# A change to a kernel

A Trainium2 kernel in raw Bass. Each change is traced through the code before it is run; then its result is given, and at the end why.

## The inputs

From the reference program:

~~~python
kernel_name = 'mk_gnn_ffn_d4_gnn_r32_f2af26'
~~~

The reference program's inputs, by name, type and shape:

~~~text
x: float32 [625, 256]
src: int32 [10000]
dst: int32 [10000]
edge_attr_128: float32 [10000, 128]
edge_attr_18: float32 [10000, 18]
edge_attr_256: float32 [10000, 256]
edge_attr_54: float32 [10000, 54]
L0_gnn_w_f1a: float32 [54, 64]
L0_gnn_w_f1b: float32 [64, 256]
L0_gnn_w_f2a: float32 [18, 64]
L0_gnn_w_f2b: float32 [64, 256]
L0_gnn_c1_wl: float32 [256, 256]
L0_gnn_c1_bl: float32 [256]
L0_gnn_c1_wr: float32 [256, 256]
L0_gnn_c2_wl: float32 [256, 256]
L0_gnn_c2_bl: float32 [256]
L0_gnn_c2_wr: float32 [256, 256]
L0_gnn_lin1_w: float32 [256, 256]
L0_gnn_lin1_b: float32 [256]
L0_gnn_lin2_w: float32 [256, 256]
L0_gnn_lin2_b: float32 [256]
L0_gnn_cat_w: float32 [512, 256]
L0_gnn_cat_b: float32 [256]
L0_gnn_gn_w: float32 [256]
L0_gnn_gn_b: float32 [256]
L0_gnn_gn_ms: float32 [256]
L0_ffn_Wr: float32 [256, 8]
L0_ffn_br: float32 [8]
L0_ffn_W1: float32 [8, 256, 512]
L0_ffn_b1: float32 [8, 512]
L0_ffn_W2: float32 [8, 512, 256]
L0_ffn_b2: float32 [8, 256]
L0_ffn_gamma: float32 [256]
L0_ffn_beta: float32 [256]
L1_gnn_Wn: float32 [256, 256]
L1_gnn_bn: float32 [256]
L1_gnn_We: float32 [256, 128]
L1_gnn_be: float32 [256]
L1_gnn_attn: float32 [1, 1, 256]
L1_ffn_Wr: float32 [256, 8]
L1_ffn_br: float32 [8]
L1_ffn_W1: float32 [8, 256, 256]
L1_ffn_b1: float32 [8, 256]
L1_ffn_g1: float32 [8, 256]
L1_ffn_be1: float32 [8, 256]
L1_ffn_m1: float32 [8, 256]
L1_ffn_v1: float32 [8, 256]
L1_ffn_W2: float32 [8, 256, 256]
L1_ffn_b2: float32 [8, 256]
L1_ffn_g2: float32 [8, 256]
L1_ffn_be2: float32 [8, 256]
L1_ffn_m2: float32 [8, 256]
L1_ffn_v2: float32 [8, 256]
L1_ffn_Wo: float32 [8, 256, 256]
L1_ffn_bo: float32 [8, 256]
L2_gnn_W1: float32 [256, 128]
L2_gnn_b1: float32 [128]
L2_gnn_g1: float32 [128]
L2_gnn_be1: float32 [128]
L2_gnn_W2: float32 [128, 64]
L2_gnn_b2: float32 [64]
L2_gnn_g2: float32 [64]
L2_gnn_be2: float32 [64]
L2_gnn_Wfc: float32 [448, 256]
L2_gnn_bfc: float32 [256]
L2_ffn_gate_w: float32 [256, 16]
L2_ffn_gate_b: float32 [16]
L2_ffn_w1: float32 [16, 256, 512]
L2_ffn_b1: float32 [16, 512]
L2_ffn_w2: float32 [16, 512, 256]
L2_ffn_b2: float32 [16, 256]
L2_ffn_gamma: float32 [256]
L2_ffn_beta: float32 [256]
L3_gnn_W_l: float32 [256, 256]
L3_gnn_b_l: float32 [256]
L3_gnn_W_r: float32 [256, 256]
L3_gnn_ln_gamma: float32 [256]
L3_gnn_ln_beta: float32 [256]
L3_ffn_W_fx: float32 [256, 512]
L3_ffn_b_fx: float32 [512]
L3_ffn_W_x: float32 [256, 512]
L3_ffn_b_x: float32 [512]
L3_ffn_W_slice: float32 [64, 64]
L3_ffn_b_slice: float32 [64]
L3_ffn_W_q: float32 [64, 64]
L3_ffn_W_k: float32 [64, 64]
L3_ffn_W_v: float32 [64, 64]
L3_ffn_W_out: float32 [512, 256]
L3_ffn_b_out: float32 [256]
L3_ffn_temperature: float32 [1, 8, 1, 1]
~~~

## The kernel

This version passes the check below. Parts that the changes do not touch are left out, as marked.

~~~python
from contextlib import ExitStack
import numpy as np
import concourse.bass as bass
from concourse import mybir
F32 = mybir.dt.float32
BF16 = mybir.dt.bfloat16
F16 = mybir.dt.float16
I32 = mybir.dt.int32
ALU = mybir.AluOpType
ACT = mybir.ActivationFunctionType
AX = mybir.AxisListType
N, C, E = 625, 256, 10000
P, KC = 128, C // 128
# ... lines 14 to 47 left out
    def do(self, ins, sem=None):
        self(ins, sem)
        self.settle()
class Memory:
    def __init__(self, nc, ctx):
        def sb(name, shape, dt=F32):
            return ctx.enter_context(nc.sbuf_tensor(name, shape, dt))
# ... lines 55 to 69 left out
        self.srci = sb("srci", [TP, ET], I32)
        self.dsti = sb("dsti", [TP, ET], I32)
# ... lines 72 to 81 left out
        self.end_rows = nc.dram_tensor("end_rows", (3, ET, TP), F16, kind="Internal").ap()
        self.words = sb("words", [1, NQ // 2], I32)
# ... lines 84 to 90 left out
class Stage:
# ... lines 92 to 103 left out
    def sb(self, name, shape, dt=F32):
        return self.ctx.enter_context(self.nc.sbuf_tensor(f"{self.name}_{name}", shape, dt))
    def credit(self, eng, *names):
        for name in names:
            eng.nop(nofuse=True).then_inc(self.sem(name), 1)
# ... lines 109 to 136 left out
def setup(nc, m, A):
    with ExitStack() as ctx:
        st = Stage(nc, ctx, "setup")
        ramp = st.sb("ramp", [P, 640], I32)
        pint = st.sb("pint", [P, 1], I32)
        block = ctx.enter_context(nc.Block())
        @block.sync
        def _(sp):
            sp.dma_start(m.x[:, :, :], A["x"].rearrange("(t p) c -> p t c", p=TP)).then_inc(st.sem("loads"), 16)
            sp.dma_start(m.cols[:, :], A["cols"]).then_inc(st.sem("loads"), 16)
            sp.dma_start(m.rows[:, :], A["rows"][None, :].to_broadcast([P, NROW])).then_inc(st.sem("loads"), 16)
# ... lines 148 to 169 left out
def l0_gnn(nc, m, A):
    names = ["c1_wl", "c1_wr", "c2_wl", "c2_wr", "lin1_w", "lin2_w"]
    with ExitStack() as ctx:
# ... lines 173 to 176 left out
        table = nc.dram_tensor("l0_nodes", (N, C), F32, kind="Internal").ap()
# ... lines 178 to 181 left out
        with ExitStack() as inner:
            sb = Stage(nc, inner, "l0e").sb
            idx = sb("idx", [TP, 8], I32)
# ... lines 185 to 194 left out
            def _(sp):
# ... lines 196 to 198 left out
                sp.dma_start(table.rearrange("(t p) c -> p t c", p=TP), m.xn[:, :, :]).then_inc(s("table"), 16)
                with sp.Fori(0, NQ // 2) as i:
                    for h in range(2):
                        sp.wait_ge(s(f"feat_used{h}"), i + 1)
                        sp.dma_start(feat[h][:, :], A["featT"][:, bass.ds(i * 1000 + h * 500, 500)])\
                            .then_inc(s(f"feat{h}"), 16)
                        sp.wait_ge(s(f"quad_used{h}"), i + 1)
                        sp.dma_start(gate[h][:, :, :], gate_d[bass.ds(i * 2 + h, 1)].rearrange("q p u c -> (q p) u c"))\
# ... lines 207 to 209 left out
            def _(pool):
                steps = Steps(pool, s("pool"))
                norm_pool(nc, m, pool, st, steps)
                pool.wait_ge(s("table"), 16)
                with pool.Fori(0, NQ // 2) as i:
                    for h in range(2):
                        pool.wait_ge(s(f"quad_used{h}"), i + 1)
                        pool.nop(nofuse=True)
                        nc.gpsimd.tensor_copy(idx[:, 4 * h:4 * h + 4], m.srci[:, bass.ds(i * 8 + 4 * h, 4)])\
                            .then_inc(s("idx"), 1)
                        pool.wait_ge(s("idx"), i * 2 + (h + 1))
                        pool.nop(nofuse=True)
                        for u in range(4):
                            pool.indirect_dma_start(
                                out=xg[h][:, u, :], out_offset=None, in_=table,
                                in_offset=bass.IndirectOffsetOnAxis(ap=idx[:, 4 * h + u:4 * h + u + 1], axis=0),
# ... lines 226 to 235 left out
            def _(dve):
# ... lines 237 to 239 left out
                with dve.Fori(0, NQ // 2) as i:
                    word = word_of(dve, m, i)
                    for h in range(2):
                        dve.wait_ge(s(f"msg_used{h}"), i + 1)
                        for t in range(NT):
                            with dve.If(has(word, h, t)):
                                nc.vector.tensor_tensor(oh[h][:, :, t * TP:(t + 1) * TP],
                                                        m.iota16[0:TP, t * TP:(t + 1) * TP].unsqueeze(1).to_broadcast([TP, 4, TP]),
                                                        m.dst16[:, bass.ds(i * 8 + 4 * h, 4)].unsqueeze(2).to_broadcast([TP, 4, TP]),
# ... lines 249 to 412 left out
def l0_ffn(nc, m, A):
    NE, F, FK = 8, 512, 4
    ROWLEN = 2052
    CAPACITY = float(int(np.ceil(N * 1.25 / NE)))
    with ExitStack() as ctx:
        st = Stage(nc, ctx, "l0f")
        s, sb = st.sem, st.sb
# ... lines 420 to 430 left out
        row_idx = sb("row_idx", [P, 2], I32)
# ... lines 432 to 441 left out
        def _(pool):
            steps = Steps(pool, s("pool"))
            norm_pool(nc, m, pool, st, steps)
            for j in range(2):
                pool.wait_ge(s("chosen"), j + 1)
                pool.indirect_dma_start(out=expert[j][:, :], out_offset=None, in_=A["l0f_experts"],
                                        in_offset=bass.IndirectOffsetOnAxis(ap=row_idx[:, j:j + 1], axis=0))\
# ... lines 449 to 472 left out
        def _(dve):
# ... lines 474 to 476 left out
            steps.do(nc.vector.tensor_reduce(xsum[:, :], m.xnT[:, :, :], AX.X, ALU.add))
# ... lines 478 to 481 left out
            def softmax_top(n, logits):
                steps.do(nc.vector.tensor_reduce(c[:, 2:3], logits, AX.X, ALU.max))
# ... lines 484 to 498 left out
            for j in range(2):
                steps.do(nc.vector.tensor_reduce(c[:, 4 + j:5 + j], left, AX.X, ALU.max))
                steps.do(nc.vector.tensor_scalar(r[:, 10, :], left, c[:, 4 + j:5 + j], -1000.0, ALU.is_equal, ALU.mult))
                steps.do(nc.vector.tensor_tensor(r[:, 10, :], r[:, 10, :], m.iota[:, 0:NE], ALU.add))
                steps.do(nc.vector.tensor_reduce(c[:, 6 + j:7 + j], r[:, 10, :], AX.X, ALU.min))
# ... lines 504 to 578 left out
def word_of(eng, m, i):
    return eng.value_load(m.words[0:1, bass.ds(i, 1)], min_val=0, max_val=1023)
def has(word, h, t):
    return (word & (1 << (NT * h + t))) > 0
def edges(nc, m, A):
    with ExitStack() as ctx:
        st = Stage(nc, ctx, "edg")
        s, sb = st.sem, st.sb
# ... lines 587 to 607 left out
        def _(sp):
# ... lines 609 to 613 left out
            sp.dma_start(srow[:, :], m.end_rows[0].rearrange("t p -> (t p)")[None, :].to_broadcast([TP, E])).then_inc(s("srow"), 16)
            with sp.Fori(0, NQ // 2) as i:
                for h in range(2):
                    sp.wait_ge(s(f"ea_used{h}"), i + 1)
                    sp.dma_start(ea[h][:, :, :], ea_d[bass.ds(i * 2 + h, 1)].rearrange("q p u c -> (q p) u c"))\
                        .then_inc(s(f"ea{h}"), 16)
        @block.gpsimd
        def _(pool):
            st.credit(pool, "ea_used0", "ea_used1")
            pool.wait_ge(s("vrow"), 2)
            with pool.Fori(0, NQ // 2) as i:
                for h in range(2):
                    pool.wait_ge(s(f"ea{h}"), (i + 1) * 16)
                    pool.wait_ge(s(f"prod_used{h}"), i + 1)
                    nc.gpsimd.tensor_tensor(prod[h][:, :, :], ea[h][:, :, :],
                                            vrow[:, :].unsqueeze(1).to_broadcast([TP, 4, P]), ALU.mult)\
# ... lines 630 to 647 left out
        def _(dve):
# ... lines 649 to 652 left out
            for j, (n, ends) in enumerate((("src", m.src), ("dst", m.dst))):
# ... lines 654 to 657 left out
                steps.do(nc.vector.tensor_reduce(place[:, j, :], above[:, 1:NT, :].rearrange("p t e -> p e t"), AX.X, ALU.add))
                steps.do(nc.vector.scalar_tensor_tensor(place[:, j, :], place[:, j, :], -float(TP), ends[:, :], ALU.mult, ALU.add),
                         s("places"))
            steps(nc.vector.tensor_reduce(per_quad[:, :, :].rearrange("p q t -> p t q"),
                                          m.inside["dst"][:, :, :].rearrange("p t (q u) -> p t q u", u=4), AX.X, ALU.add), s("per_group"))
# ... lines 663 to 667 left out
            steps.do(nc.vector.tensor_tensor(bits[:, :, :], bits[:, :, :],
                                             power[:, :].unsqueeze(1).to_broadcast([1, NQ // 2, 2 * NT]), ALU.mult))
            with nc.allow_low_precision("sums of powers of two under 1024"):
                steps(nc.vector.tensor_reduce(m.words[:, :], bits[:, :, :], AX.X, ALU.add), s("tables"))
# ... lines 672 to 675 left out
            dve.wait_ge(s("tables"), 1)
            with dve.Fori(0, NQ // 2) as i:
                word = word_of(dve, m, i)
                for h in range(2):
                    dve.wait_ge(s(f"oh_used{h}"), i + 1)
                    for u in range(4):
                        nc.vector.tensor_scalar(ohs[h][:, u, :], m.iota16[0:TP, 0:N], m.src[:, bass.ds(i * 8 + (4 * h + u), 1)],
                                                None, ALU.is_equal).then_inc(s("ohs"), 1)
                    for t in range(NT):
                        with dve.If(has(word, h, t)):
                            nc.vector.tensor_tensor(ohd[h][:, :, t * TP:(t + 1) * TP],
                                                    m.iota16[0:TP, t * TP:(t + 1) * TP].unsqueeze(1).to_broadcast([TP, 4, TP]),
                                                    m.dst16[:, bass.ds(i * 8 + 4 * h, 4)].unsqueeze(2).to_broadcast([TP, 4, TP]),
                                                    ALU.is_equal)
                    dve.wait_ge(s(f"ea_used{h}"), i + 2)
                    nc.vector.tensor_reduce(m.score_e[:, bass.ds(i * 8 + 4 * h, 4)], prod[h][:, :, :], AX.X, ALU.add)\
# ... lines 692 to 695 left out
        def _(pe):
# ... lines 697 to 715 left out
            pe.wait_ge(s("tables"), 1)
# ... lines 717 to 741 left out
def l1_gnn(nc, m, A):
# ... lines 743 to 745 left out
    with ExitStack() as ctx:
        st = Stage(nc, ctx, "l1g")
        s, sb = st.sem, st.sb
        arow_d = nc.dram_tensor("l1_scores", (ET, TP), F32, kind="Internal").ap()
        table = nc.dram_tensor("l1_nodes", (N, C), F32, kind="Internal").ap()
# ... lines 751 to 763 left out
        idx = sb("idx", [TP, 8], I32)
# ... lines 765 to 779 left out
        def _(sp):
            sp.dma_start(wnT[:, :, :], A["wnT"].rearrange("p (k n) -> p k n", k=KC)).then_inc(s("w"), 16)
            row = lambda n: m.end_rows[n].rearrange("t p -> (t p)")[None, :].to_broadcast([TP, E])
            sp.wait_ge(s("hs"), NT)
            sp.dma_start(table.rearrange("(t p) c -> p t c", p=TP), hs[:, :, :]).then_inc(s("table"), 16)
# ... lines 785 to 790 left out
            with sp.Fori(0, E // (5 * CH)) as i:
                for h in range(5):
                    sp.wait_ge(s(f"max_done{h}"), i + 1)
                    sp.dma_start(arow[h],
                                 arow_d.rearrange("t p -> (t p)")[bass.ds(i * (5 * CH) + h * CH, CH)][None, :].to_broadcast([TP, CH]))\
                        .then_inc(s(f"arow{h}"), 16)
        @block.gpsimd
        def _(pool):
            steps = Steps(pool, s("pool"))
            norm_pool(nc, m, pool, st, steps)
            pool.wait_ge(s("table"), 16)
            with pool.Fori(0, NQ // 2) as i:
                for h in range(2):
                    pool.wait_ge(s(f"kept{h}"), i + 1)
                    pool.nop(nofuse=True)
                    nc.gpsimd.tensor_copy(idx[:, 4 * h:4 * h + 4], m.srci[:, bass.ds(i * 8 + 4 * h, 4)]).then_inc(s("idx"), 1)
                    pool.wait_ge(s("idx"), i * 2 + (h + 1))
                    pool.nop(nofuse=True)
                    for u in range(4):
                        pool.indirect_dma_start(
                            out=hg[h][:, u, :], out_offset=None, in_=table,
                            in_offset=bass.IndirectOffsetOnAxis(ap=idx[:, 4 * h + u:4 * h + u + 1], axis=0),
                        ).then_inc(s(f"hg{h}"), 16)
        @block.scalar
        def _(act):
# ... lines 816 to 822 left out
            def keep(first, last):
                with act.Fori(first, last) as i:
                    for h in range(2):
                        act.wait_ge(s(f"hg{h}"), (i + 1) * 64)
                        act.nop(nofuse=True)
                        nc.scalar.activation(G[:, bass.ds(i * 8 + 4 * h, 4), 0:C], hg[h][:, :, :], ACT.Copy)\
# ... lines 829 to 834 left out
        def _(dve):
# ... lines 836 to 847 left out
            def picked(n, bank, turn):
# ... lines 849 to 851 left out
                steps.do(nc.vector.tensor_tensor(sel[n].rearrange("p e (j t) -> p e j t", t=NT), values,
                                                 m.inside[n][:, :, :].rearrange("p t e -> p e t").unsqueeze(2).to_broadcast([TP, ET, 3, NT]),
                                                 ALU.mult))
                steps.do(nc.vector.tensor_reduce(got[:, :], sel[n], AX.X, ALU.add))
# ... lines 856 to 867 left out
            with dve.Fori(0, E // (5 * CH)) as i:
                for h in range(5):
                    word = word_of(dve, m, i * 5 + h)
                    dve.wait_ge(s(f"arow{h}"), (i + 1) * 16)
                    for t in range(NT):
                        edges_of_t = (word & ((1 << t) | (1 << (NT + t)))) > 0
                        with dve.If(edges_of_t) as branch:
                            nc.vector.tensor_scalar(off[:, :], drow[:, bass.ds(i * (5 * CH) + h * CH, CH)], dcol[:, t:t + 1],
                                                    -BIG, ALU.not_equal, ALU.mult).then_inc(s("off"), 1)
                            dve.wait_ge(s("off"), i * (10 * NT) + (2 * (h * NT + t) + 1))
                            dve.nop(nofuse=True)
# ... lines 879 to 881 left out
                            dve.nop(nofuse=True)
                        with dve.Else():
                            dve.nop(nofuse=True).then_inc(s("off"), 2)
# ... lines 885 to 890 left out
            with dve.Fori(0, NQ // 2) as i:
                word = word_of(dve, m, i)
                for h in range(2):
                    dve.wait_ge(s(f"woh_used{h}"), i + 1)
                    for t in range(NT):
                        with dve.If(has(word, h, t)):
                            for u in range(4):
                                nc.vector.tensor_scalar(woh[:, h, u, t * TP:(t + 1) * TP], m.iota[0:TP, t * TP:(t + 1) * TP],
                                                        m.dst[:, bass.ds(i * 8 + (4 * h + u), 1)],
                                                        w[:, bass.ds(i * 8 + (4 * h + u), 1)], ALU.is_equal, ALU.mult)
# ... lines 901 to 913 left out
        def _(pe):
# ... lines 915 to 947 left out
            with pe.Fori(0, NQ // 2) as i:
                word = word_of(pe, m, i)
                for h in range(2):
                    pe.wait_ge(s(f"kept{h}"), i + 2)
                    pe.wait_ge(s(f"woh{h}"), i + 1)
                    for t in range(NT):
                        with pe.If(has(word, h, t)):
                            for u in range(4):
                                nc.tensor.matmul(m.ps[0:TP, t, 0:C + 1], woh[:, h, u, t * TP:(t + 1) * TP],
                                                 G[:, bass.ds(i * 8 + (4 * h + u), 1), :].rearrange("p a c -> p (a c)"),
# ... lines 958 to 960 left out
class Experts:
    def __init__(self, hidden):
# ... lines 963 to 972 left out
        self.uses = [len(range(b, len(self.units), 8)) for b in range(8)]
        self.at = {u: k for k, u in enumerate(self.units)}
    def before(self, k, i):
        return i * self.uses[k % 8] + (k // 8 + 1)
    def left(self, k, i):
        return i * self.uses[k % 8] + (k // 8 + 2)
    def after(self, k, i):
        return i * self.uses[k % 8] + (k // 8 + 1)
# ... lines 981 to 984 left out
    def load(self, sp, s, i, bufs, source, again=True):
        for layer in range(len(self.hidden) + 1):
            for e in range(2):
                if again:
                    k = self.last_reader(layer, e)
                    sp.wait_ge(s(f"made{k % 8}"), self.after(k, i) - self.uses[k % 8])
                sp.dma_start(bufs[layer][e][:, :], source[bass.ds(i * 2 + e, 1), layer].rearrange("a p n -> (a p) n"))\
# ... lines 992 to 1016 left out
    def scalar(self, nc, m, act, s, i, hT, coef):
        for k, (layer, e, part, c) in enumerate(self.units):
            if layer < len(self.hidden):
# ... lines 1020 to 1022 left out
                act.nop(nofuse=True)
                nc.scalar.activation(hT[layer][e][:, c, a:b], m.ps[:, k % 8, 0:b - a], ACT.Relu, bias=bias, scale=scale)\
                    .then_inc(s(f"free{k % 8}"), 1)
    def vector(self, nc, m, dve, s, i, gate, acc):
        final = len(self.hidden)
        for k, (layer, e, t, _) in enumerate(self.units):
            if layer == final:
                dve.wait_ge(s(f"made{k % 8}"), self.after(k, i))
                j = self.at[(final, 1 - e, t, 0)]
                dve.wait_ge(s(f"free{j % 8}"), self.left(j, i) - (self.uses[j % 8] if e == 0 else 0))
                nc.vector.scalar_tensor_tensor(acc[:, t, :], m.ps[0:TP, k % 8, 0:C], gate[:, t, bass.ds(i * 2 + e, 1)],
# ... lines 1034 to 1060 left out
def l1_ffn(nc, m, A):
    NE = 8
    plan = Experts([2, 2])
    with ExitStack() as ctx:
        st = Stage(nc, ctx, "l1f")
        s, sb = st.sem, st.sb
# ... lines 1067 to 1099 left out
        def coef(layer, e, c):
            return coefs[:, 2 * layer, bass.ds(e * 2 + c, 1)], coefs[:, 2 * layer + 1, bass.ds(e * 2 + c, 1)]
# ... lines 1102 to 1111 left out
        def _(dve):
# ... lines 1113 to 1117 left out
            steps.do(nc.vector.tensor_reduce(top[:, :], score[:, :, :], AX.X, ALU.max))
            steps(nc.vector.tensor_tensor(score[:, :, :], score[:, :, :], top[:, :].unsqueeze(2).to_broadcast([TP, NT, NE]),
                                          ALU.subtract), s("exp_in"))
            dve.wait_ge(s("exp_out"), 1)
            steps.do(nc.vector.tensor_reduce(tot[:, :], gate[:, :, :], AX.X, ALU.add))
            steps.do(nc.vector.reciprocal(top[:, :], tot[:, :]))
            steps(nc.vector.tensor_tensor(gate[:, :, :], gate[:, :, :], top[:, :].unsqueeze(2).to_broadcast([TP, NT, NE]),
# ... lines 1125 to 1129 left out
            for b in range(8):
                dve.wait_ge(s(f"free{b}"), plan.uses[b] * (NE // 2) + 1)
# ... lines 1132 to 1146 left out
        s, sb = st.sem, st.sb
# ... lines 1148 to 1198 left out
            steps = Steps(dve, s("dve"))
            for t in range(NT):
                steps(nc.vector.tensor_copy(adj[:, t, :], m.count[:, t, :]))
            steps.settle()
            for t in range(NT):
                steps(nc.vector.tensor_tensor(adj[:, t, t * TP:(t + 1) * TP], adj[:, t, t * TP:(t + 1) * TP],
                                              m.ident[0:TP, 0:TP], ALU.add), s("adj"))
            norm_vector(nc, m, dve, st, steps)
            dve.wait_ge(s("dinv"), 1)
            for t in range(NT):
                steps(nc.vector.tensor_scalar(diag[:, t, :], m.ident[0:TP, 0:TP], dinv[:, t:t + 1], None, ALU.mult), s("diag"))
            dve.wait_ge(s("dinvT"), 2)
            dve.wait_ge(s("w"), 32)
            for n, d in enumerate(dims):
                bias, gam, bet = [m.col("L2_gnn_" + x)[:, 0:1] for x in ("b1", "g1", "be1")] if n == 0 else \
                    [b2[:, x:x + 1] for x in range(3)]
                for i, (a, b) in enumerate(HALF):
                    dve.wait_ge(s(f"o_made{n}"), i + 1)
                    steps.do(nc.vector.tensor_tensor(o[n][0:d, a:b], m.ps[0:d, 1 + i, 0:b - a], dinvT[0:d, a:b], ALU.mult))
                    steps.do(nc.vector.tensor_scalar(o[n][0:d, a:b], o[n][0:d, a:b], bias, None, ALU.add))
                for t in range(NT):
                    steps(nc.vector.bn_stats(bst[0:d, t, :], o[n][0:d, t * TP:(t + 1) * TP]))
                steps.settle()
                steps(nc.vector.bn_aggr(bmv[0:d, :], bst[0:d, :, :].rearrange("p t s -> p (t s)")), s("bn_var"))
                dve.wait_ge(s("bn_rstd"), n + 1)
                steps.do(nc.vector.tensor_tensor(bt[0:d, 2:3], bt[0:d, 1:2], gam, ALU.mult))
                steps.do(nc.vector.tensor_tensor(bt[0:d, 4:5], bmv[0:d, 0:1], bt[0:d, 2:3], ALU.mult))
                steps(nc.vector.tensor_tensor(bt[0:d, 3:4], bet, bt[0:d, 4:5], ALU.subtract), s("bn_coef"))
                if n == 0:
                    dve.wait_ge(s("xT"), 1)
            for t in range(NT):
                dve.wait_ge(s("fc_made"), t + 1)
                steps.do(nc.vector.tensor_scalar(res[:, t, :], m.ps[0:TP, 3 + t, 0:C], 0.0, None, ALU.max))
                steps(nc.vector.tensor_tensor(m.x[:, t, :], m.x[:, t, :], res[:, t, :], ALU.add))
            steps.settle()
        @block.tensor
        def _(pe):
            pe.wait_ge(s("adj"), NT)
            for d in range(NT):
                for t in range(NT):
                    ins = nc.tensor.matmul(m.ps[0:TP, 5, d:d + 1], adj[:, t, d * TP:(d + 1) * TP], m.ones[0:TP, 0:1],
                                           start=t == 0, stop=t == NT - 1)
            ins.then_inc(s("deg_made"), 1)
            norm_tensor(nc, m, pe, st)
            pe.wait_ge(s("xnT_done"), XNT)
            pe.wait_ge(s("w"), 32)
            pe.wait_ge(s("diag"), NT)
            for t in range(NT):
                b, c = (1, t * TP) if t < 4 else (2, 0)
                ins = nc.tensor.matmul(m.ps[:, b, c:c + TP], m.ones[0:TP, :], diag[:, t, :], start=True, stop=True)
                if t >= 3:
                    ins.then_inc(s("dinvT_made"), 1)
            for t in range(NT):
                for k in range(KC):
                    ins = nc.tensor.matmul(m.ps[0:TP, 3 + t, 0:D1], m.xnT[:, k, t * TP:(t + 1) * TP], w1[:, k, :],
                                           start=k == 0, stop=k == KC - 1)
                ins.then_inc(s("h_made0"), 1)
            for n, (d, h) in enumerate(((D1, h1), (D2, h2))):
                if n == 1:
                    pe.wait_ge(s("xT"), 1)
                    for t in range(NT):
                        nc.tensor.matmul(m.ps[0:TP, 3 + t, 0:D2], xT[0][:, t * TP:(t + 1) * TP], w2[:, :], start=True,
                                         stop=True).then_inc(s("h_made1"), 1)
                pe.wait_ge(s(f"h{n}"), NT)
                pe.wait_ge(s("dinvT"), 2)
                for i, (a, b) in enumerate(HALF):
                    for t in range(NT):
                        ins = nc.tensor.matmul(m.ps[0:d, 1 + i, 0:b - a], h[:, t, :], adj[:, t, a:b], start=t == 0,
                                               stop=t == NT - 1)
                    ins.then_inc(s(f"o_made{n}"), 1)
            pe.wait_ge(s("xT"), 2)
            for t in range(NT):
                cols = slice(t * TP, (t + 1) * TP)
                parts = [(m.xnT[:, 0, cols], wfc[:, 0, :]), (m.xnT[:, 1, cols], wfc[:, 1, :]), (xT[0][:, cols], wfc[:, 2, :]),
                         (xT[1][0:D2, cols], wfc[0:D2, 3, :]), (m.ones[0:1, 0:TP], m.row("L2_gnn_bfc", 1))]
                for j, (lhsT, rhs) in enumerate(parts):
                    ins = nc.tensor.matmul(m.ps[0:TP, 3 + t, 0:C], lhsT, rhs, start=j == 0, stop=j == 4)
                ins.then_inc(s("fc_made"), 1)
def l2_ffn(nc, m, A):
    NE, NB = 16, 26
# ... lines 1279 to 1285 stand in the diff
        w1 = [sb(f"w1{h}", [P, 1024]) for h in range(2)]
        w2 = [sb(f"w2{h}", [P, 1024]) for h in range(2)]
        empty = sb("empty", [P, C])
        xb = [sb(f"xb{h}", [P, C]) for h in range(2)]
        xT = [sb(f"xT{h}", [P, KC, P]) for h in range(2)]
        hT = [sb(f"hT{h}", [P, 4, P]) for h in range(2)]
        yb = [sb(f"yb{h}", [P, C]) for h in range(2)]
        yg = sb("yg", [TP, 2, NT, C])
        score = sb("score", [TP, NT, NE])
        left = sb("left", [TP, NT, NE])
        pick = sb("pick", [TP, 2, NT, NE])
        at = sb("at", [TP, 2, NT, NE])
        low = sb("low", [TP, NT, NE])
        top = sb("top", [TP, 8, NT])
        gate = sb("gate", [TP, NT, NE])
        gateT = sb("gateT", [NE, N])
        chosen = sb("chosen", [TP, NT, NE], BF16)
        lower = sb("lower", [TP, TP], BF16)
        all16 = sb("all16", [TP, TP], BF16)
        blocks = sb("blocks", [TP, NE])
        ends = [sb(f"ends{v}", [TP, NE]) for v in range(2)]
        first = sb("first", [TP, NE])
        slot = sb("slot", [TP, 2, NT])
# ... lines 1309 to 1314 stand in the diff
        block = ctx.enter_context(nc.Block())
        def expert_of(eng, b):
            return eng.value_load(table[0:1, 0, bass.ds(b, 1)], min_val=0, max_val=NE - 1)
        def used(eng, b):
            return eng.value_load(table[0:1, 1, bass.ds(b, 1)], min_val=0, max_val=1) > 0
        @block.sync
        def _(sp):
# ... lines 1322 to 1328 stand in the diff
                for h in range(2):
                    e = expert_of(sp, i * 2 + h)
                    with sp.If(used(sp, i * 2 + h)):
                        for l, (w, last_use) in enumerate(((w1, "h_made1"), (w2, "y_made"))):
# ... lines 1333 to 1338 stand in the diff
            st.credit(pool, "yb_free0", "yb_free1")
            steps(nc.gpsimd.memset(empty[:, :], 0.0), s("empty"))
            norm_pool(nc, m, pool, st, steps)
            pool.wait_ge(s("cleared"), 16)
            pool.wait_ge(s("slots"), 1)
            for t in range(NT):
                for j in range(2):
                    pool.indirect_dma_start(out=xs_d, out_offset=bass.IndirectOffsetOnAxis(ap=slot_i[:, j, t:t + 1], axis=0),
# ... lines 1347 to 1366 stand in the diff
                                            in_offset=bass.IndirectOffsetOnAxis(ap=slot_i[:, j, t:t + 1], axis=0))\
                        .then_inc(s(f"yg{t}"), 16)
            pool.wait_ge(s("z_stats"), NT)
            steps.do(nc.gpsimd.tensor_scalar(m.veps[0:TP, :], m.mv[:, :, 1], 1e-5, None, ALU.add))
            steps(nc.gpsimd.tensor_tensor(m.rstd[0:TP, :], m.veps[0:TP, :], m.mhalf[0:TP, 0:NT], ALU.pow), s("z_rstd"))
        @block.scalar
        def _(act):
            st.credit(act, "hT0", "hT1")
            norm_scalar(nc, m, act, st)
            act.wait_ge(s("exp_in"), 1)
# ... lines 1377 to 1382 stand in the diff
                    with act.If(used(act, i * 2 + h)):
                        for c in range(4):
                            if c % 2 == 0:
                                act.wait_ge(s(f"h_made{c // 2}{h}"), i + 2)
# ... lines 1387 to 1392 stand in the diff
                return ap.unsqueeze(2).to_broadcast([TP, NT, NE])
            steps = Steps(dve, s("dve"))
            st.credit(dve, "y_taken0", "y_taken1")
            steps(nc.vector.memset(all16[:, :], 1.0))
            steps(nc.vector.tensor_scalar(lower[:, :], m.iota16[0:TP, 0:TP], m.pcol[0:TP, :], None, ALU.is_gt), s("lower"))
            norm_vector(nc, m, dve, st, steps)
            dve.wait_ge(s("scores"), NT)
            steps.do(nc.vector.tensor_copy(score[:, :, :], m.ps[0:TP, 3, 0:NT * NE].rearrange("p (t e) -> p t e", t=NT)))
            iota = m.iota[0:TP, 0:NE].unsqueeze(1).to_broadcast([TP, NT, NE])
            src = score
            for j in range(2):
                steps.do(nc.vector.tensor_reduce(top[:, j, :], src[:, :, :], AX.X, ALU.max))
                steps.do(nc.vector.tensor_tensor(low[:, :, :], src[:, :, :], wide(top[:, j, :]), ALU.is_equal))
                steps.do(nc.vector.tensor_scalar(low[:, :, :], low[:, :, :], -1000.0, None, ALU.mult))
                steps.do(nc.vector.tensor_tensor(low[:, :, :], low[:, :, :], iota, ALU.add))
                steps.do(nc.vector.tensor_reduce(top[:, 4 + j, :], low[:, :, :], AX.X, ALU.min))
                steps.do(nc.vector.tensor_tensor(pick[:, j, :, :], low[:, :, :], wide(top[:, 4 + j, :]), ALU.is_equal))
                if j == 0:
                    steps.do(nc.vector.tensor_scalar(low[:, :, :], pick[:, 0, :, :], -1e30, None, ALU.mult))
                    steps.do(nc.vector.tensor_tensor(left[:, :, :], score[:, :, :], low[:, :, :], ALU.add))
                    src = left
            steps(nc.vector.tensor_tensor(chosen[:, :, :], pick[:, 0, :, :], pick[:, 1, :, :], ALU.add), s("chosen"))
            steps(nc.vector.tensor_tensor(top[:, 2, :], top[:, 1, :], top[:, 0, :], ALU.subtract), s("exp_in"))
            dve.wait_ge(s("ranked"), 1)
            nodes = m.ps[0:TP, 7, 0:NE]
            steps.do(nc.vector.tensor_scalar(blocks[:, :], nodes, 0.5, None, ALU.is_ge))
            for k in range(1, NT):
                steps.do(nc.vector.scalar_tensor_tensor(blocks[:, :], nodes, k * P + 0.5, blocks[:, :], ALU.is_ge, ALU.add))
            src, d = blocks, 1
            while d < NE:
                dst = ends[1] if src is ends[0] else ends[0]
                steps(nc.vector.tensor_copy(dst[:, 0:d], src[:, 0:d]))
                steps.do(nc.vector.tensor_tensor(dst[:, d:NE], src[:, d:NE], src[:, 0:NE - d], ALU.add))
                src, d = dst, 2 * d
            end = src
            steps.do(nc.vector.tensor_tensor(first[:, :], end[:, :], blocks[:, :], ALU.subtract))
            steps.do(nc.vector.scalar_tensor_tensor(low[:, :, :], first[:, :].unsqueeze(1).to_broadcast([TP, NT, NE]), float(P),
                                                    m.ps[0:TP, 6, 0:NT * NE].rearrange("p (t e) -> p t e", t=NT), ALU.mult, ALU.add))
            for j in range(2):
                steps(nc.vector.tensor_tensor(at[:, j, :, :], pick[:, j, :, :], low[:, :, :], ALU.mult))
            steps.settle()
            steps.do(nc.vector.tensor_reduce(slot[:, :, :], at[:, :, :, :], AX.X, ALU.add))
            steps(nc.vector.tensor_copy(slot_i[:, :, :], slot[:, :, :]), s("slots"))
            steps.do(nc.vector.tensor_tensor(after[:, :, :], m.iota[0:1, 0:NB].unsqueeze(2).to_broadcast([1, NB, NE]),
# ... lines 1437 to 1443 stand in the diff
            steps.do(nc.vector.tensor_tensor(top[:, 6, :], top[:, 3, :], top[:, 7, :], ALU.mult))
            steps.do(nc.vector.tensor_tensor(low[:, :, :], pick[:, 0, :, :], wide(top[:, 7, :]), ALU.mult))
            steps.do(nc.vector.tensor_tensor(left[:, :, :], pick[:, 1, :, :], wide(top[:, 6, :]), ALU.mult))
            steps(nc.vector.tensor_tensor(gate[:, :, :], low[:, :, :], left[:, :, :], ALU.add), s("gate"))
            def turned(i, h, more):
                dve.wait_ge(s(f"x_turned{h}"), i + (more + 1))
                nc.vector.tensor_copy(xT[h][:, :, :], m.ps[:, h, 0:KC * P].rearrange("p (k n) -> p k n", k=KC))\
                    .then_inc(s(f"xT{h}"), 1)
            turned(0, 0, 1)
            with dve.Fori(0, NB // 2) as i:
                for h in range(2):
                    with dve.If(used(dve, i * 2 + h)):
                        turned(i, 1 - h, h + 1)
                        dve.wait_ge(s(f"y_made{h}"), i + 2)
                        dve.wait_ge(s(f"yb_free{h}"), i + 1)
                        nc.vector.tensor_copy(yb[h][:, :], m.ps[:, 6 + h, 0:C]).then_inc(s(f"y_taken{h}"), 1)
            dve.wait_ge(s("acc"), NT)
            for t in range(NT):
                dve.wait_ge(s(f"yg{t}"), 32)
                for j in range(2):
                    steps.do(nc.vector.scalar_tensor_tensor(acc[:, t, :], yg[:, j, t, :], top[:, 7 - j, t:t + 1], acc[:, t, :],
                                                            ALU.mult, ALU.add))
            for t in range(NT):
                steps(nc.vector.tensor_tensor(z[:, t, :], acc[:, t, :], m.xn[:, t, :], ALU.add))
            steps.settle()
            norm_tail(nc, m, dve, s, steps, z, acc, "L2_ffn_gamma", "L2_ffn_beta")
        @block.tensor
        def _(pe):
            st.credit(pe, *[f"{n}{h}" for n in ("x_turned", "h_made0", "h_made1", "y_made") for h in range(2)])
            norm_tensor(nc, m, pe, st)
            gate_tensor(nc, m, pe, s, wr, NE, "L2_ffn_gate_b", b2)
            pe.wait_ge(s("lower"), 1)
            pe.wait_ge(s("chosen"), 1)
            for t in range(NT):
                for u in range(t + 1):
                    nc.tensor.matmul(m.ps[0:TP, 6, t * NE:(t + 1) * NE], (lower if u == t else all16)[:, :], chosen[:, u, :],
                                     start=u == 0, stop=u == t)
            for u in range(NT):
                ins = nc.tensor.matmul(m.ps[0:TP, 7, 0:NE], all16[:, :], chosen[:, u, :], start=u == 0, stop=u == NT - 1)
            ins.then_inc(s("ranked"), 1)
            pe.wait_ge(s("slots"), 1)
            gate_turn(nc, m, pe, s, gate, gateT, NE, b2)
            pe.wait_ge(s("acc"), NT)
            def turn(i, h, more):
                pe.wait_ge(s(f"xb{h}"), i * 16 + 16 * more)
                for k in range(KC):
                    ins = nc.tensor.transpose(m.ps[:, h, k * P:(k + 1) * P], xb[h][:, k * P:(k + 1) * P], m.ident[:, :])
                ins.then_inc(s(f"x_turned{h}"), 1)
            turn(0, 0, 1)
            with pe.Fori(0, NB // 2) as i:
                for h in range(2):
                    with pe.If(used(pe, i * 2 + h)):
                        pe.wait_ge(s(f"w0{h}"), (i + 1) * 16)
                        pe.wait_ge(s(f"xT{h}"), i + 1)
                        pe.wait_ge(s(f"hT{h}"), i * 4 + 1)
                        for c in range(4):
                            for k in range(KC):
                                ins = nc.tensor.matmul(m.ps[:, 2 + c // 2 * 2 + h, (c % 2) * P:(c % 2 + 1) * P],
                                                       w1[h][:, (k * 4 + c) * P:(k * 4 + c + 1) * P], xT[h][:, k, :],
                                                       start=k == 0, stop=k == KC - 1)
                            if c % 2:
                                ins.then_inc(s(f"h_made{c // 2}{h}"), 1)
                        turn(i, 1 - h, h + 1)
                        pe.wait_ge(s(f"w1{h}"), (i + 1) * 16)
                        pe.wait_ge(s(f"y_taken{h}"), i + 1)
                        for c in range(4):
                            pe.wait_ge(s(f"hT{h}"), i * 4 + (c + 2))
                            ins = nc.tensor.matmul(m.ps[:, 6 + h, 0:C], hT[h][:, c, :], w2[h][:, c * C:(c + 1) * C],
                                                   start=c == 0, stop=c == 3)
                        ins.then_inc(s(f"y_made{h}"), 1)
def norm_tail(nc, m, dve, s, steps, z, other, gamma, beta, extra=None):
    for t in range(NT):
        steps(nc.vector.bn_stats(m.stats[:, t, :], z[:, t, :]))
    steps.settle()
    for t in range(NT):
        steps(nc.vector.bn_aggr(m.mv[:, t, :], m.stats[:, t, :]), s("z_stats"))
    if extra is not None:
        for t in range(NT):
            steps(nc.vector.tensor_tensor(m.x[:, t, :], m.x[:, t, :], extra[:, t, :], ALU.add))
    dve.wait_ge(s("z_rstd"), 1)
# ... lines 1524 to 1537 left out
        s, sb = st.sem, st.sb
# ... lines 1539 to 1605 left out
def l3_ffn(nc, m, A):
    NH, D, G = 8, 64, 64
    SCALE = D ** -0.5
    with ExitStack() as ctx:
        st = Stage(nc, ctx, "l3f")
        s, sb = st.sem, st.sb
# ... lines 1612 to 1673 left out
        def _(dve):
# ... lines 1675 to 1677 left out
            for c in range(KC):
                dve.wait_ge(s("wc_made"), c + 1)
                steps(nc.vector.tensor_tensor(wc[:, c, :, :], m.ps[:, 3 + c, :].rearrange("p (h g) -> p h g", h=NH),
                                              itemp[:, :].unsqueeze(2).to_broadcast([P, NH, G]), ALU.mult), s("wc"))
            dve.wait_ge(s("bc_made"), 1)
            steps.do(nc.vector.tensor_tensor(bc[:, :, :], m.ps[0:1, 5, :].rearrange("p (h g) -> p h g", h=NH),
                                             m.row("L3_ffn_b_slice", 1).unsqueeze(1).to_broadcast([1, NH, G]), ALU.add))
            steps(nc.vector.tensor_tensor(bc[:, :, :], bc[:, :, :], itemp[0:1, :].unsqueeze(2).to_broadcast([1, NH, G]),
                                          ALU.mult), s("wc"))
            norm_vector(nc, m, dve, st, steps)
            for t in range(NT):
                dve.wait_ge(s("logits"), t + 1)
                lg = m.ps[0:TP, (3, 4, 5, 6, 7)[t], :].rearrange("p (h g) -> p h g", h=NH)
                steps.do(nc.vector.tensor_reduce(mx[:, t, :], lg, AX.X, ALU.max))
                steps(nc.vector.tensor_tensor(sw[:, t, :, :], lg, mx[:, t, :].unsqueeze(2).to_broadcast([TP, NH, G]),
                                              ALU.subtract), s("sw_in"))
            for t in range(NT):
                dve.wait_ge(s("sw_exp"), t + 1)
                steps.do(nc.vector.tensor_reduce(mx[:, t, :], sw[:, t, :, :], AX.X, ALU.add))
                steps.do(nc.vector.reciprocal(rs[:, t, :], mx[:, t, :]))
                steps(nc.vector.tensor_tensor(sw[:, t, :, :], sw[:, t, :, :], rs[:, t, :].unsqueeze(2).to_broadcast([TP, NH, G]),
# ... lines 1699 to 1711 left out
            steps.do(nc.vector.tensor_reduce(amx[:, :], lg, AX.X, ALU.max))
            steps(nc.vector.tensor_tensor(at[:, :, :], lg, amx[:, :].unsqueeze(2).to_broadcast([G, NH, G]), ALU.subtract), s("at_in"))
            dve.wait_ge(s("at_exp"), 1)
            steps.do(nc.vector.tensor_reduce(amx[:, :], at[:, :, :], AX.X, ALU.add))
            steps.do(nc.vector.reciprocal(amx[:, :], amx[:, :]))
            steps(nc.vector.tensor_tensor(at[:, :, :], at[:, :, :], amx[:, :].unsqueeze(2).to_broadcast([G, NH, G]), ALU.mult), s("at"))
# ... lines 1718 to 1859 left out
def kernel(**inputs):
# ... lines 1861 to 1864 left out
    A = {n: nc.dram_tensor("in_" + n, a.shape, mybir.dt.from_np(a.dtype), kind="ExternalInput").ap()
         for n, a in arrays.items()}
    out = nc.dram_tensor("out_x", (N, C), F32, kind="ExternalOutput").ap()
# ... lines 1868 to 1870 left out
~~~

## The check

Each version is built for the chip and then run in the instruction-level simulator with its race detector on. The run must end, and the outputs must be finite and agree with the reference within bounds. A version can fail by a data race, a semaphore race, a deadlock, NaN or inf, wrong values, a read of memory that it has not written, or a refusal by the build. The simulator fills memory that was never written with NaN and refuses most reads of bytes that still belong to an earlier tile.

## Change 1, to the kernel above

~~~diff
--- before.py
+++ after.py
@@ -1279,7 +1279,7 @@
     with ExitStack() as ctx:
         st = Stage(nc, ctx, "l2f")
         s, sb = st.sem, st.sb
-        xs_d = nc.dram_tensor("l2_sorted", ((NB + 1) * P, C), F32, kind="Internal").ap()
+        xs_d = nc.dram_tensor("l2_sorted", ((NB + 2) * P, C), F32, kind="Internal").ap()
         y_d = nc.dram_tensor("l2_results", (NB * P, C), F32, kind="Internal").ap()
         wr = sb("wr", [P, KC, NE])
         b2 = sb("b2", [NE, C])
@@ -1309,6 +1309,8 @@
         slot_i = sb("slot_i", [TP, 2, NT], I32)
         after = sb("after", [1, NB, NE])
         owner = sb("owner", [1, NB])
+        uses = sb("uses", [1, 2])
+        uses_i = sb("uses_i", [1, 2], I32)
         table = sb("table", [1, 2, NB], I32)
         acc = sb("acc", [TP, NT, C])
         z = sb("z", [TP, NT, C])
@@ -1322,7 +1324,7 @@
             sp.dma_start(wr[:, :, :], A["l2f_wr"].rearrange("p (k e) -> p k e", k=KC)).then_inc(s("small"), 16)
             sp.dma_start(b2[:, :], A["L2_ffn_b2"]).then_inc(s("small"), 16)
             sp.wait_ge(s("empty"), 1)
-            sp.dma_start(xs_d.rearrange("(b p) c -> p b c", p=P), empty[:, :].unsqueeze(1).to_broadcast([P, NB + 1, C]))\
+            sp.dma_start(xs_d.rearrange("(b p) c -> p b c", p=P), empty[:, :].unsqueeze(1).to_broadcast([P, NB + 2, C]))\
                 .then_inc(s("cleared"), 16)
             sp.wait_ge(s("tables"), 1)
             with sp.Fori(0, NB // 2) as i:
@@ -1333,6 +1335,9 @@
                             sp.wait_ge(s(f"{last_use}{h}"), i + 1)
                             sp.dma_start(w[h][:, :], A["l2f_w"][bass.ds(e, 1), l].rearrange("a p n -> (a p) n"))\
                                 .then_inc(s(f"w{l}{h}"), 16)
+                        sp.nop(nofuse=True).then_inc(s("no_results"), 16)
+                    with sp.Else():
+                        sp.dma_start(y_d[bass.ds((i * 2 + h) * P, P), :], empty[:, :]).then_inc(s("no_results"), 16)
         @block.gpsimd
         def _(pool):
             steps = Steps(pool, s("pool"))
@@ -1347,20 +1352,15 @@
                                             in_=m.xn[:, t, :], in_offset=None).then_inc(s("sorted"), 16)
             pool.wait_ge(s("sorted"), 160)
             pool.wait_ge(s("tables"), 1)
-            pool.dma_start(xb[0][:, :], xs_d[0:P, :]).then_inc(s("xb0"), 16)
+            pool.nop(nofuse=True).then_inc(s("rows_sorted"), 1)
             with pool.Fori(0, NB // 2) as i:
                 for h in range(2):
                     with pool.If(used(pool, i * 2 + h)):
-                        pool.wait_ge(s(f"x_turned{1 - h}"), i + (h + 1))
-                        pool.dma_start(xb[1 - h][:, :], xs_d[bass.ds((i * 2 + (h + 1)) * P, P), :]).then_inc(s(f"xb{1 - h}"), 16)
                         pool.wait_ge(s(f"y_taken{h}"), i + 2)
                         pool.dma_start(y_d[bass.ds((i * 2 + h) * P, P), :], yb[h][:, :]).then_inc(s(f"y_out{h}"), 16)
                         pool.wait_ge(s(f"y_out{h}"), i * 16 + 16)
                         pool.nop(nofuse=True).then_inc(s(f"yb_free{h}"), 1)
-                    with pool.Else():
-                        pool.dma_start(y_d[bass.ds((i * 2 + h) * P, P), :], empty[:, :]).then_inc(s(f"y_out{h}"), 16)
-            for h in range(2):
-                pool.wait_ge(s(f"y_out{h}"), 16 * (NB // 2))
+            pool.wait_ge(s("no_results"), 16 * NB)
             for t in range(NT):
                 for j in range(2):
                     pool.indirect_dma_start(out=yg[:, j, t, :], out_offset=None, in_=y_d,
@@ -1377,6 +1377,9 @@
             nc.scalar.activation(top[:, 3, :], top[:, 2, :], ACT.Exp).then_inc(s("exp_out"), 1)
             gate_scalar(nc, m, act, s, gateT, acc, NE)
             act.wait_ge(s("tables"), 1)
+            act.wait_ge(s("rows_sorted"), 1)
+            for h in range(2):
+                act.dma_start(xb[h][:, :], xs_d[h * P:(h + 1) * P, :]).then_inc(s(f"xb{h}"), 16)
             with act.Fori(0, NB // 2) as i:
                 for h in range(2):
                     e = expert_of(act, i * 2 + h)
@@ -1387,6 +1390,11 @@
                                 act.nop(nofuse=True)
                             nc.scalar.activation(hT[h][:, c, :], m.ps[:, 2 + c // 2 * 2 + h, (c % 2) * P:(c % 2 + 1) * P], ACT.Relu,
                                                  bias=m.col("L2_ffn_b1")[:, bass.ds(e * 4 + c, 1)]).then_inc(s(f"hT{h}"), 1)
+                        act.wait_ge(s(f"x_turned{h}"), i + 2)
+                        act.dma_start(xb[h][:, :], xs_d[bass.ds((i * 2 + (h + 2)) * P, P), :]).then_inc(s(f"xb{h}"), 16)
+            for h in range(2):
+                n = act.value_load(uses_i[0:1, h:h + 1], min_val=1, max_val=NB // 2)
+                act.wait_ge(s(f"xb{h}"), n * 16 + 16)
         @block.vector
         def _(dve):
             def wide(ap):
@@ -1437,7 +1445,10 @@
                                              end[0:1, :].unsqueeze(1).to_broadcast([1, NB, NE]), ALU.is_ge))
             steps.do(nc.vector.tensor_reduce(owner[:, :], after[:, :, :], AX.X, ALU.add))
             steps(nc.vector.tensor_scalar(table[:, 0, :], owner[:, :], float(NE - 1), None, ALU.min))
-            steps.do(nc.vector.tensor_scalar(table[:, 1, :], owner[:, :], NE - 0.5, None, ALU.is_lt), s("tables"))
+            steps(nc.vector.tensor_scalar(table[:, 1, :], owner[:, :], NE - 0.5, None, ALU.is_lt))
+            steps.do(nc.vector.tensor_scalar(owner[:, :], owner[:, :], NE - 0.5, None, ALU.is_lt))
+            steps.do(nc.vector.tensor_reduce(uses[:, :], owner[:, :].rearrange("p (i h) -> p h i", h=2), AX.X, ALU.add))
+            steps.do(nc.vector.tensor_copy(uses_i[:, :], uses[:, :]), s("tables"))
             dve.wait_ge(s("exp_out"), 1)
             steps.do(nc.vector.tensor_scalar(top[:, 6, :], top[:, 3, :], 1.0, None, ALU.add))
             steps.do(nc.vector.reciprocal(top[:, 7, :], top[:, 6, :]))
~~~

### Trace

1. The diff, hunk by hunk.
 - `xs_d` grows from NB+1 = 27 to NB+2 = 28 blocks of 128 rows.
 - New SBUF tensors `uses` [1,2] F32 and `uses_i` [1,2] I32.
 - The clearing DMA covers 28 blocks; semaphore `cleared`, 16.
 - In the sync loop a used block ends with a nop adding 16 to `no_results`; an unused block writes `empty` to its rows of `y_d`, also 16.
 - Pool loses the `xb` loads, the `Else`, and the final `y_out` waits; it gains `rows_sorted` += 1 and `wait_ge(no_results, 16 * NB)`.
 - The scalar engine waits `rows_sorted`, loads `xb[0]` and `xb[1]`, reloads `xb[h]` after each used block, and ends with waits on `xb{h}` at a loaded count.
 - The vector engine turns `owner` into flags, sums them per parity, converts to `uses_i`, and moves the `tables` increment to that copy.

2. How many blocks are used? `table[:, 1, :]` is `owner` < 15.5, and `owner` counts the ends at or below b, so the used blocks are a prefix 0..T-1. There are 1250 assignments over 16 experts. T is at most 25, because 16 partly filled blocks leave 1234 entries, giving 9 more full ones. T is at least 10. Hence even uses lie in 5..13 and odd uses in 5..12, inside `min_val=1, max_val=13`.

3. Largest index read from `xs_d`. The load in block b reads block b+2. With T = 25 the last used b is 24 (i=12, h=0), so block 26, rows 3328..3455 of 3584. Even b = 25 would read block 27, the last one. The destination view is [128, 28, 256] and the source broadcasts `empty` to the same shape. All rows are written before `cleared` reaches 16, which pool awaits before scattering.

4. Do the scalar-queue reads of `xs_d` follow the scatters? Pool has `wait_ge(s("sorted"), 160)`, ten DMAs of 16, so 160 needs every one. The nop after it raises `rows_sorted`, and `act.wait_ge(s("rows_sorted"), 1)` stands before the first load. A nop by itself is no completion signal, but the preceding wait has already established that the DMAs here are complete.

5. The `xb` handshake, first trip. `x_turned0` and `x_turned1` start at 1 by credit. Both first loads give `xb0` = `xb1` = 16. PE `turn(0, 0, 1)` waits `xb0` >= 16 and sets `x_turned0` = 2. In (0,0) PE does its h matmuls, then `turn(0, 1, 1)`: `xb1` >= 16, `x_turned1` = 2. Scalar in (0,0) waits `x_turned0` >= 2, true once block 0 is transposed, and loads block 2 into `xb[0]`: `xb0` = 32. In (0,1) PE does `turn(0, 0, 2)`: `xb0` >= 32, exactly that load. Scalar in (0,1) waits `x_turned1` >= 2 and loads block 3: `xb1` = 32.

6. Middle and last trips. At i=4, h=0 PE wants `xb1` >= 80; the first load and the four loads of i=0..3 make 80, and the newest is block 9 = 2*4+1. At h=1 it wants `xb0` >= 96: first load plus five, newest block 10. With T = 25, at (12,0) `turn(12, 1, 1)` wants 208 and finds 16 + 12*16 = 208, block 25. Can a reload overwrite a block still being transposed? The increment sits on the last transpose, and the Trainium skill's TensorE page says matmuls complete in program order, so both transposes have finished reading.

7. Can a wait on `xb{h}` be met by two loads together? The next load into the same buffer is issued only after `x_turned{h}`, which PE raises only after its wait on the previous load. One load per semaphore is in flight, so no mixing.

8. Is there a cycle? Scalar in (i,1) needs `h_made` for that block, and PE issues those matmuls before its `turn(i, 0, 2)`. That turn needs the load ending scalar's (i,0), which needs `x_turned0` = i+2 and, ahead of it, that block's `h_made` waits, all raised by PE before that turn. PE's `hT` wait follows the activations, which precede the reload. The order closes without a loop.

9. Final drain. Each parity receives 16 + 16 * uses. For T = 25: `xb0` 16 + 13*16 = 224 and `n * 16 + 16` with n = 13 is 224; `xb1` 208 with n = 12 likewise. No unconsumed load remains in flight. `uses_i` is read after `tables`, which the copy itself raises.

10. The `no_results` count. Each of 26 blocks contributes 16 exactly once, 416 in total, and pool waits for 416; no subset reaches it. Nops are mixed with DMAs, and the skill's DMA page advises a dedicated semaphore that is zero at first DMA use. Is that breached harmfully? Nops come first, so it stands at 160 or more when the first DMA uses it. Only the full total is awaited here; a nop adding more than 1 exists in `then_inc(s("off"), 2)`. A residual doubt remains about a builder check, with no line showing one.

11. Does the gather from `y_d` see everything? Used rows: pool awaits `y_out{h}` >= i*16+16 inside every used block, and the prefix property makes that exact, so the removed final waits lose nothing. Unused rows: the 416 wait. The two writers touch disjoint rows. `empty` was awaited by sync before `cleared`.

12. New vector lines. `owner` is complete, since its reduction used `steps.do`. Two unsettled reads feed `table`, then `owner` is overwritten in place. Is that write-after-read safe? All three are on VectorE; the skill says its queue is strict FIFO, and the hazard it warns of is read-after-write. Likely, though no wait stands between them. The reduction then follows a settled `owner`: view [1,2,13], F32 sum, exact; the copy follows a settled `uses`. `table` itself precedes `tables` because later settles stand between, the exact form of `settle` lying in left-out lines.

13. Operands and hidden neighbours. A scalar-queue plain DMA is HWDGE, legal; `xb` [128,256] F32 matches `xs_d`, no cast. Growth in SBUF is two tiny tensors. PSUM banks 0 and 1 keep the same PE/vector handshake; scalar only waits there.

14. Weighing: the riskiest new access is the reload of `xb[h]` while PE may still read it, closed by `act.wait_ge(s(f"x_turned{h}"), i + 2)`. Smaller doubts are the mixed `no_results` semaphore and the in-place `owner`. Neither leads to a failure in the printed lines, so a pass is the forecast.

Verdict before the run: it passes the check (chance of passing: 81 in 100).

### Result

The version passed the check.

## Why change 1 passed

A near version failed with a semaphore race:

~~~text
SemaphoreRace: Pool (I-6294) clears semaphore 142:l2f_xb0 from 160 to 0 but is not ordered after these increments of it, which may then land after it:
  Activation (I-5731) (incremented it to 160)
~~~

From that version to this one:

~~~diff
--- before.py
+++ after.py
@@ -1310,4 +1310,6 @@
         after = sb("after", [1, NB, NE])
         owner = sb("owner", [1, NB])
+        uses = sb("uses", [1, 2])
+        uses_i = sb("uses_i", [1, 2], I32)
         table = sb("table", [1, 2, NB], I32)
         acc = sb("acc", [TP, NT, C])
@@ -1391,4 +1393,7 @@
                         act.wait_ge(s(f"x_turned{h}"), i + 2)
                         act.dma_start(xb[h][:, :], xs_d[bass.ds((i * 2 + (h + 2)) * P, P), :]).then_inc(s(f"xb{h}"), 16)
+            for h in range(2):
+                n = act.value_load(uses_i[0:1, h:h + 1], min_val=1, max_val=NB // 2)
+                act.wait_ge(s(f"xb{h}"), n * 16 + 16)
         @block.vector
         def _(dve):
@@ -1441,5 +1446,8 @@
             steps.do(nc.vector.tensor_reduce(owner[:, :], after[:, :, :], AX.X, ALU.add))
             steps(nc.vector.tensor_scalar(table[:, 0, :], owner[:, :], float(NE - 1), None, ALU.min))
-            steps.do(nc.vector.tensor_scalar(table[:, 1, :], owner[:, :], NE - 0.5, None, ALU.is_lt), s("tables"))
+            steps(nc.vector.tensor_scalar(table[:, 1, :], owner[:, :], NE - 0.5, None, ALU.is_lt))
+            steps.do(nc.vector.tensor_scalar(owner[:, :], owner[:, :], NE - 0.5, None, ALU.is_lt))
+            steps.do(nc.vector.tensor_reduce(uses[:, :], owner[:, :].rearrange("p (i h) -> p h i", h=2), AX.X, ALU.add))
+            steps.do(nc.vector.tensor_copy(uses_i[:, :], uses[:, :]), s("tables"))
             dve.wait_ge(s("exp_out"), 1)
             steps.do(nc.vector.tensor_scalar(top[:, 6, :], top[:, 3, :], 1.0, None, ALU.add))
~~~

The riskiest place is the end of the prefetch. After every used block the scalar engine reloads `xb[h]` two blocks ahead, while PE's `turn` goes only one block ahead, so the load issued in the last used block has no reader: no `turn` waits for it. Each `xb{h}` gets 16 from the first load and 16 per used block of its parity, 16 + 16·n in all, and n depends on the routing.

The closing lines are `n = act.value_load(uses_i[0:1, h:h + 1], ...)` and `act.wait_ge(s(f"xb{h}"), n * 16 + 16)`, with `uses_i` computed from `owner` before `tables` is raised. They make the scalar engine see the full count before its part of the stage ends.

The near version lacks exactly these lines. Its message says Pool "clears semaphore 142:l2f_xb0 from 160 to 0" while unordered after the Activation increment that made it 160. Since 160 = 16 + 9·16, that run had nine used even blocks, and the increment is likely the ninth reload, awaited by nobody. The rule comes from the message: a clear must be ordered after every earlier increment of its semaphore. The clearing code lies in left-out lines.

On a chip (not run), a late increment could land after the clear, leaving the semaphore wrong for whatever uses it next.

The trace in hindsight. Step 9 decided it: it counted 16 + 16·uses against `n * 16 + 16` and found "No unconsumed load remains in flight". It did not name what an undrained load would break, the clear of the semaphore at the end of the stage.

Two details in step 10 hold on a recount. "it stands at 160 or more when the first DMA uses it" is right: the used blocks are a prefix of at least ten, and sync runs their nops first, so 10·16 = 160. The remaining phrase, "no subset reaches it", is right: 26·16 = 416.

Step 12 rested on left-out `settle`. The pass settles the doubts about `no_results` and the in-place `owner` for the checker only.

To carry over. When a prefetch loop issues loads whose last one has no reader, check that some engine waits for the semaphore's full final count, data-dependent trips included, before the semaphore is cleared.
